# A change to a kernel

A Trainium2 kernel in raw Bass. Each change is traced through the code before it is run; then its result is given, and at the end why.

## The inputs

From the reference program:

~~~python
kernel_name = 'mk_recurrent_d4_jaxref_r8_4d6f2a'
~~~

The reference program's inputs, by name, type and shape:

~~~text
L0_attn_x: float32 [16, 256, 128]
L0_attn_Wq: float32 [128, 512]
L0_attn_Wk: float32 [128, 512]
L0_attn_Wv: float32 [128, 512]
L0_attn_betas: float32 [1, 8, 1, 64]
L0_attn_Wo: float32 [512, 128]
L0_ffn_W_fc: float32 [512, 128]
L0_ffn_ln_w: float32 [512]
L0_ffn_ln_b: float32 [512]
L0_ffn_W_proj: float32 [128, 512]
L1_attn_W_qkv: float32 [128, 384]
L1_attn_b_qkv: float32 [384]
L1_attn_W_proj: float32 [128, 128]
L1_attn_b_proj: float32 [128]
L1_ffn_router_kernel_DE: float32 [128, 8]
L1_ffn_kernel_gating_EDF: float32 [8, 128, 256]
L1_ffn_kernel_up_EDF: float32 [8, 128, 256]
L1_ffn_kernel_down_EFD: float32 [8, 256, 128]
L2_attn_Wq: float32 [128, 128]
L2_attn_bq: float32 [128]
L2_attn_Wk: float32 [128, 128]
L2_attn_bk: float32 [128]
L2_attn_Wv: float32 [128, 128]
L2_attn_bv: float32 [128]
L2_attn_Wo: float32 [128, 128]
L2_attn_bo: float32 [128]
L2_attn_beta: float32 [1]
L2_ffn_wg: float32 [128, 8]
L2_ffn_w1: float32 [8, 128, 512]
L2_ffn_b1: float32 [8, 512]
L2_ffn_w2: float32 [8, 512, 128]
L2_ffn_b2: float32 [8, 128]
L3_attn_in_proj_w: float32 [512, 128]
L3_attn_conv_w: float32 [256, 4]
L3_attn_conv_b: float32 [256]
L3_attn_x_proj_w: float32 [96, 256]
L3_attn_dt_proj_w: float32 [256, 64]
L3_attn_dt_proj_b: float32 [256]
L3_attn_A_log: float32 [256, 16]
L3_attn_D: float32 [256]
L3_attn_out_proj_w: float32 [128, 256]
L3_ffn_Wq: float32 [128, 128]
L3_ffn_bq: float32 [128]
L3_ffn_Wk: float32 [128, 128]
L3_ffn_bk: float32 [128]
L3_ffn_Wv: float32 [128, 128]
L3_ffn_bv: float32 [128]
L3_ffn_Wo: float32 [128, 128]
L3_ffn_bo: float32 [128]
L3_ffn_Wg: float32 [128, 8]
L3_ffn_bg: float32 [8]
L3_ffn_W1: float32 [8, 128, 512]
L3_ffn_b1: float32 [8, 512]
L3_ffn_W2: float32 [8, 512, 128]
L3_ffn_b2: float32 [8, 128]
L3_ffn_g1: float32 [128]
L3_ffn_be1: float32 [128]
L3_ffn_g2: float32 [128]
L3_ffn_be2: float32 [128]
~~~

## The kernel

This version passes the check below. Parts that the changes do not touch are left out, as marked.

~~~python
from contextlib import ExitStack
import concourse.bass as bass
from concourse import mybir
ALU = mybir.AluOpType
ACT = mybir.ActivationFunctionType
AX = mybir.AxisListType.X
F32 = mybir.dt.float32
P = 128
NSEQ, T, D = 16, 256, 128
TILES = T // P
LN_EPS = 1e-5
LAYERS = 4
# ... lines 13 to 19 left out
ROWS = 32
GR = ROWS // HD1
def later(n):
    return not isinstance(n, int) or n > 0
# ... lines 24 to 27 left out
def layer_norm_buffers(nc, ctx, c):
    c.stats = ctx.enter_context(nc.sbuf_tensor("ln_stats", [P, TILES, 6], F32))
    c.meanvar = ctx.enter_context(nc.sbuf_tensor("ln_meanvar", [P, TILES, 2], F32))
# ... lines 31 to 33 left out
    c.xn = ctx.enter_context(nc.sbuf_tensor("xn", [P, TILES, D], F32))
# ... lines 35 to 38 left out
    before = nc.snapshot_sems()
# ... lines 40 to 42 left out
class NormSems:
    def __init__(self, sem, name):
        self.var_ready = sem(name + "_var_ready")
        self.rstd_ready = sem(name + "_rstd_ready")
# ... lines 47 to 56 left out
def norm_power(nc, c, s, m):
    nc.gpsimd.wait_ge(s.var_ready, m + 1)
    nc.gpsimd.tensor_tensor(c.rstd[:, :], c.var_eps[:, :], c.minus_half[:, 0:TILES], ALU.pow).then_inc(s.rstd_ready, 1)
def norm_apply(nc, c, s, m, first):
    nc.vector.wait_ge(s.rstd_ready, m + 1)
# ... lines 62 to 64 left out
        done = nc.vector.tensor_scalar(c.xn[:, a, :], c.x[:, 2 * m + a, :], c.meanvar[:, a, 0:1],
                                       c.rstd[:, a:a + 1], ALU.subtract, ALU.mult)
# ... lines 67 to 70 left out
        done = nc.tensor.transpose(bank[:, a * P:(a + 1) * P], c.xn[:, a, :], c.ident[:, :])
# ... lines 72 to 87 left out
SG = 4
# ... lines 89 to 111 left out
def route_exp(nc, r, n):
    nc.scalar.wait_ge(r.shifted, n + 1)
    nc.scalar.activation(r.logits[:, :, :], r.logits[:, :, :], ACT.Exp).then_inc(r.exped, 1)
# ... lines 115 to 138 left out
def setup(nc, ctx, ctx01, A, c):
    def sb_all(name, shape):
        return ctx.enter_context(nc.sbuf_tensor(name, shape, F32))
    def sb(name, shape):
        return ctx01.enter_context(nc.sbuf_tensor(name, shape, F32))
# ... lines 144 to 154 left out
    c.same_head = sb_all("same_head", [P, 3, P])
# ... lines 156 to 190 left out
    with ExitStack() as tmp:
        wfc = tmp.enter_context(nc.sbuf_tensor("wfc", [P, F0 // P, D], F32))
        wproj = tmp.enter_context(nc.sbuf_tensor("wproj", [P, F0], F32))
        ones = tmp.enter_context(nc.sbuf_tensor("ones", [P, P], F32))
# ... lines 195 to 200 left out
        def _(sp):
# ... lines 202 to 235 left out
            sp.dma_start(c.x2_sorted.rearrange("(t p) d -> p t d", p=P),
                         c.x[:, TILES * NSEQ:TILES * NSEQ + 1, :].to_broadcast([P, TILES * NSEQ + RT2, D])).then_inc(c.x2_zeroed, 16)
            sp.dma_start(c.y2_sorted[TRASH2:, :].rearrange("(a p) d -> p a d", p=P),
                         c.x[:, TILES * NSEQ:TILES * NSEQ + 1, :].to_broadcast([P, RT2, D])).then_inc(c.w2_loaded, 16)
# ... lines 240 to 292 left out
        def _(pe):
            pe.wait_ge(consts_made, 1)
            pe.wait_ge(abs_sums, 1)
            nc.tensor.matmul(bank[2][:, 0:2], ones[:, :], sums[:, :], start=True, stop=True).then_inc(totals, 1)
# ... lines 297 to 301 left out
def layer0(nc, c):
    with ExitStack() as ctx:
        def sb(name, shape):
            return ctx.enter_context(nc.sbuf_tensor("a0_" + name, shape, F32))
        def sem(name):
            return layer_semaphore(nc, "l0_" + name)
        bank = [ctx.enter_context(nc.psum_tensor(f"l0_bank{i}", [P, 512], F32)) for i in range(8)]
        hid_bank, dot_bank, mem_bank, proj_bank = bank[0:2], bank[2:4], bank[4:6], bank[6:8]
        qk = sb("qk", [P, NCH0, 2, T])
# ... lines 311 to 323 left out
        rden = sb("rden", [P, 2, TILES, HALF0])
# ... lines 325 to 327 left out
        attT = sb("attT", [P, TILES, NCH0, P])
# ... lines 329 to 340 left out
        v_in_psum = sem("v_in_psum")
        v_taken = sem("v_taken")
# ... lines 343 to 370 left out
        def _(pe):
            def turn_x(m):
                if later(m):
                    pe.wait_ge(mem_taken, 2 * m)
                norm_transpose(nc, c, s, m, proj_bank[0])
            def project_qk(m, j):
                if j == 0:
                    pe.wait_ge(xnT_copied, m + 1)
                else:
                    pe.wait_ge(qk_copied, NCH0 * m + j - 1 if j >= 2 else NCH0 * m) if later(m) or j >= 2 else None
                cols = slice(j * P, (j + 1) * P)
                b = proj_bank[(j + 1) % 2]
                nc.tensor.matmul(b[:, 0:T], c.wq0[:, cols], c.xnT[:, :], start=True, stop=True)
                nc.tensor.matmul(b[:, T:2 * T], c.wk0[:, cols], c.xnT[:, :],
                                 start=True, stop=True).then_inc(qk_in_psum, 1)
            def project_v(m, a):
                pe.wait_ge(qk_copied, NCH0 * m + 3 + a)
                nc.tensor.matmul(proj_bank[(a + 1) % 2][:, :], c.xnT[:, a * P:(a + 1) * P], c.wv0[:, :],
                                 start=True, stop=True).then_inc(v_in_psum, 1)
            pe.sem_inc(mem_taken, 1)
            pe.sem_inc(dot_taken, 1)
            pe.sem_inc(sz_taken, TILES)
            turn_x(0)
            for j in range(NCH0):
                project_qk(0, j)
            for a in range(TILES):
                project_v(0, a)
            with pe.Fori(0, NSEQ) as n:
                def own_scores():
                    for odd in range(2):
                        rows = slice(DK0 * odd, DK0 * odd + DK0)
                        for ag in range(AG):
                            a, pair = divmod(ag, H0 // 2)
                            for g in range(P // SEG):
                                t0 = a * P + g * SEG
                                done = nc.tensor.matmul(
                                    dot_bank[odd][g * SEG:(g + 1) * SEG, ag * SEG:(ag + 1) * SEG],
                                    qk[rows, pair, 0, t0:t0 + SEG], qk[rows, pair, 1, t0:t0 + SEG],
# ... lines 409 to 427 left out
                def memory_out(hd):
                    if hd == 0:
                        pe.wait_ge(v_taken, TILES * n + TILES)
# ... lines 431 to 471 left out
                def project_out(a):
# ... lines 473 to 476 left out
                    for j in range(NCH0):
                        done = nc.tensor.matmul(mem_bank[a][:, D:2 * D], attT[:, a, j, :], c.wo0[:, j, :],
# ... lines 479 to 503 left out
                for j in range(NCH0):
                    project_qk(n + 1, j)
                for a in range(TILES):
                    turn_attention(a)
                for a in range(TILES):
                    project_v(n + 1, a)
                    project_out(a)
        @block.scalar
        def _(act):
            def copy_qk(m, j):
                if later(m) and j == 0:
                    act.wait_ge(scores_in_psum, 2 * m)
                act.wait_ge(qk_in_psum, NCH0 * m + j + 1)
                nc.scalar.activation(qk[:, j, :, :].rearrange("p a t -> p (a t)"), proj_bank[(j + 1) % 2][:, :],
                                     ACT.Copy).then_inc(qk_copied, 1)
            def exp_low(m, j):
                act.wait_ge(low_ready, NCH0 * m + j + 1)
                nc.scalar.activation(low[:, j % 2, :], low[:, j % 2, :], ACT.Exp).then_inc(low_exp, 1)
# ... lines 522 to 527 left out
            with act.Fori(0, NSEQ) as n:
                def copy_hT(a):
                    act.wait_ge(hT_in_psum, TILES * n + a + 1)
                    for j in range(KF):
                        done = nc.scalar.activation(hT[:, a, j, :], mem_bank[a][:, j * P:(j + 1) * P], ACT.Identity,
                                                    bias=c.lnb0[:, j:j + 1], scale=c.lnw0[:, j:j + 1])
                    done.then_inc(hT_copied, 1)
                def copy_attT(a):
                    act.wait_ge(attT_in_psum, TILES * n + a + 1)
                    nc.scalar.activation(attT[:, a, :, :].rearrange("p c t -> p (c t)"), mem_bank[a][:, :],
                                         ACT.Copy).then_inc(attT_copied, 1)
                def half_tanh(a):
                    act.wait_ge(sz_in_psum, TILES * n + a + 1)
                    nc.scalar.activation(th[:, a, :], mem_bank[a][:, 0:D], ACT.Tanh, scale=0.5).then_inc(th_ready, 1)
                for a in range(TILES):
                    act.wait_ge(shifted_ready, TILES * n + a + 1)
                    rows = shifted[:, a, :, :].rearrange("p h k -> p (h k)")
                    nc.scalar.activation(rows, rows, ACT.Exp, scale=DK0 ** -0.5).then_inc(exp_ready, 1)
# ... lines 546 to 571 left out
        def _(dve):
# ... lines 573 to 577 left out
            def take_low(m, j):
                dve.wait_ge(qk_copied, NCH0 * m + j + 1)
                v.tensor_scalar(low[:, j % 2, :], qk[:, j, :, :].rearrange("p a t -> p (a t)"), 0.0, None,
                                ALU.min).then_inc(low_ready, 1)
            def elu_plus_1(m, j):
                dve.wait_ge(low_exp, NCH0 * m + j + 1)
                v.scalar_tensor_tensor(
                    out=pos[:, j, :, :].rearrange("p a t -> p (a t)"),
                    in0=qk[:, j, :, :].rearrange("p a t -> p (a t)"), scalar=0.0,
# ... lines 587 to 599 left out
            with dve.Fori(0, NSEQ) as n:
                def take_v(a):
                    dve.wait_ge(v_in_psum, TILES * n + a + 1)
                    b = proj_bank[(a + 1) % 2]
                    v.tensor_tensor(vdot[:, a, :], b[:, :], c.gate1m[:, :], ALU.mult)
                    v.tensor_tensor(vmem[:, a, :, 0:DK0], b[:, :].rearrange("p (h v) -> p h v", h=H0),
                                    c.gate[:, :].rearrange("p (h v) -> p h v", h=H0), ALU.mult).then_inc(v_taken, 1)
# ... lines 607 to 616 left out
                def share_memory(half):
                    dve.wait_ge(mem_used, H0 * n + (half + 1) * HALF0)
                    banks = proj_bank if half == 0 else hid_bank
                    mem = [b[:, 0:HALF0 * W0].rearrange("p (h v) -> p h v", v=W0) for b in banks]
                    for a in range(TILES):
                        v.reciprocal(rden[:, half, a, :], mem[a][:, :, DK0])
                    v.drain()
                    for a in range(TILES):
                        done = v.tensor_tensor(part[:, half, a, :, :], mem[a][:, :, 0:DK0],
                                               bcast(rden[:, half, a, :], DK0), ALU.mult)
                    done.then_inc(mem_taken, 1)
                def combine(half):
                    lo, heads = half * HALF0 * DK0, slice(half * HALF0, (half + 1) * HALF0)
                    col = (1 - half) * HALF0 * DK0
# ... lines 631 to 634 left out
                    if half == 1:
                        done.then_inc(dot_taken, 1)
                    v.drain()
                    for a in range(TILES):
                        done = v.tensor_tensor(att[:, a, lo:lo + HALF0 * DK0].rearrange("p (h v) -> p h v", v=DK0),
                                               part[:, half, a, :, :], part2[:, a, :, :], ALU.add)
                    if half == 1:
# ... lines 642 to 668 left out
                v.reciprocal(recip[:, :, :].rearrange("p a h -> p (a h)"),
# ... lines 670 to 701 left out
def layer1(nc, c):
    with ExitStack() as ctx:
        def sb(name, shape, dtype=F32):
            return ctx.enter_context(nc.sbuf_tensor("b1_" + name, shape, dtype))
        def sem(name):
            return layer_semaphore(nc, "l1_" + name)
# ... lines 708 to 763 left out
        s_in_psum = sem("s_in_psum")
# ... lines 765 to 772 left out
        def _(pe):
# ... lines 774 to 783 left out
            def route(m):
                pe.wait_ge(read[2], PERB * m + 1)
                for a in range(TILES):
                    done = nc.tensor.matmul(bank[2][:, a * E1:(a + 1) * E1], c.xnT[:, a * P:(a + 1) * P],
                                            c.router1[:, :], start=True, stop=True)
                done.then_inc(logits_in_psum, 1)
            for i in range(8):
                pe.sem_inc(read[i], 1)
# ... lines 792 to 795 left out
            route(0)
            with pe.Fori(0, NSEQ) as n:
# ... lines 798 to 863 left out
                route(n + 1)
# ... lines 865 to 872 left out
                done.then_inc(s_in_psum, 1)
        @block.scalar
        def _(act):
            act.wait_ge(zeroed, 1)
            norm_copy(nc, c, s, 0, bank[5], read[5])
            with act.Fori(0, NSEQ) as n:
                def tanh_gate(k):
                    act.wait_ge(hidden_in_psum, CH * n + k + 1)
                    nc.scalar.activation(th[:, k % 2, :], bank[5 + k % 2][:, 0:T], ACT.Tanh, scale=0.5)\
                        .then_inc(th_ready, 1)
                def exp_scores(h):
                    act.wait_ge(read[1 + h % 2], PERB * n + h // 2 + 3)
                    for a, cols in enumerate((slice(0, P), slice(P, 3 * P))):
                        done = nc.scalar.activation(neg[:, h % RP, cols], neg[:, h % RP, cols], ACT.Exp,
                                                    bias=nmax[:, h % RP, a:a + 1], scale=-1.0,
# ... lines 888 to 903 left out
                for i in range(GR):
                    nc.scalar.activation(qT[:, i, :], bank[0][:, 0:T], ACT.Copy, scale=c.row_mask[:, i:i + 1])\
# ... lines 906 to 908 left out
                for k in range(H1 + 2):
# ... lines 910 to 913 left out
                    if k == 0:
                        act.wait_ge(diff_ready, n + 1)
                        nc.scalar.activation(ediff[:, :], diff[:, :], ACT.Exp).then_inc(ediff_ready, 1)
# ... lines 917 to 921 left out
                nc.scalar.activation(th_z[:, :, :], acc[:, :, :], ACT.Tanh, scale=0.5).then_inc(th_z_ready, 1)
# ... lines 923 to 930 left out
        def _(dve):
# ... lines 932 to 962 left out
            with dve.Fori(0, NSEQ) as n:
# ... lines 964 to 1000 left out
                for k in range(H1):
# ... lines 1002 to 1008 left out
                    if k == 0:
# ... lines 1010 to 1012 left out
                        nc.vector.reciprocal(first[:, :], ediff1[:, :])
# ... lines 1014 to 1036 left out
                nc.vector.reciprocal(recip[:, :, :], total[:, :, :])
# ... lines 1038 to 1046 left out
                dve.wait_ge(s_in_psum, n + 1)
                nc.vector.tensor_tensor(s_out[:, :, :], bank[0][:, 0:TILES * D].rearrange("p (a d) -> p a d", d=D),
                                        c.bproj1[:, :].unsqueeze(1).to_broadcast([P, TILES, D]), ALU.add)\
# ... lines 1050 to 1057 left out
def l2_memory(nc, ctx, c):
# ... lines 1059 to 1062 left out
    c.gate_all2 = ctx.enter_context(nc.sbuf_tensor("l2_gate_all", [P, NTK], F32))
    c.slot_all2 = ctx.enter_context(nc.sbuf_tensor("l2_slot_all", [P, NTK], mybir.dt.uint32))
def l2_attention(nc, c):
    with ExitStack() as ctx:
        def sb(name, shape, dtype=F32):
            return ctx.enter_context(nc.sbuf_tensor("c2_" + name, shape, dtype))
        def sem(name):
            return layer_semaphore(nc, "l2_" + name)
        RB, RT = RB2, RT2
        ROUND = 2 * RB
        assert NSEQ == 2 * ROUND
        turn_bank, lg_bank, cnt_bank, qk_bank, v_bank, att_bank, den_bank, s_bank = (
            ctx.enter_context(nc.psum_tensor(f"l2_{k}_bank", [P, 512], F32))
            for k in ("turn", "lg", "cnt", "qk", "v", "att", "den", "s"))
        ones = sb("ones", [P, T])
        wT = sb("wT", [P, 4, P])
        proj = sb("proj", [P, 4, P])
        brow = sb("brow", [P, 4, P])
        bcol = sb("bcol", [P, 4])
        nbeta = sb("nbeta", [P, 1])
        xn = sb("xn", [P, ROUND, TILES, D])
        xnT = sb("xnT", [P, 2, T])
        qk = sb("qk", [P, 2, 2, T])
# ... lines 1086 to 1091 stand in the diff
        most, total, top, recip, place, gate = (sb(k, [P, RT]) for k in ("most", "total", "top", "recip", "place", "gate"))
        order = sb("order", [P, RT, E2])
        mask = sb("mask", [P, RT + 1, E2])
        rank_e = sb("rank_e", [P, RT, E2])
        rank, fits, where = (sb(k, [P, RT]) for k in ("rank", "fits", "where"))
        slot = sb("slot", [P, 2, RT], mybir.dt.uint32)
        seen = sb("seen", [P, E2])
        from_end = sb("from_end", [P, E2])
        trash = sb("trash", [P, RT])
        var_ready = sem("var_ready")
        rstd_ready = sem("rstd_ready")
        xn_ready = sem("xn_ready")
        xnT_in_psum = sem("xnT_in_psum")
        xnT_ready = sem("xnT_ready")
# ... lines 1106 to 1110 left out
        logits_in_psum = sem("logits_in_psum")
        logits_taken = sem("logits_taken")
        logits_exped = sem("logits_exped")
        mask_ready = sem("mask_ready")
        count_in_psum = sem("count_in_psum")
        count_taken = sem("count_taken")
        qk_in_psum = sem("qk_in_psum")
        qk_exped = sem("qk_exped")
        qk_ready = sem("qk_ready")
        v_in_psum = sem("v_in_psum")
# ... lines 1121 to 1126 stand in the diff
        s_taken = sem("s_taken")
        slots_ready = sem("slots_ready")
        scattered = sem("scattered")
        xn_free = sem("xn_free")
        trash_loaded = sem("trash_loaded")
        act_step = sem("act_step")
        pool_step = sem("pool_step")
        block = ctx.enter_context(nc.Block())
        @block.sync
        def _(sp):
# ... lines 1137 to 1142 left out
        def _(pe):
# ... lines 1144 to 1148 left out
            for i in range(4):
                done = nc.tensor.transpose(v_bank[:, i * P:(i + 1) * P], brow[:, i, :], c.ident[:, :])
            done.then_inc(biases_turned, 1)
            def turn(m, q):
                pe.wait_ge(xn_ready, m + 1)
                if later(m):
                    pe.wait_ge(xnT_ready, m)
                for a in range(TILES):
                    done = nc.tensor.transpose(turn_bank[:, a * P:(a + 1) * P], xn[:, q, a, :], c.ident[:, :])
                done.then_inc(xnT_in_psum, 1)
            def route(m, q, batch):
                pe.wait_ge(xnT_ready, m + 1)
                if q % RB == 0 and later(m):
                    pe.wait_ge(logits_taken, batch)
                for a in range(TILES):
                    t = TILES * (q % RB) + a
# ... lines 1165 to 1177 stand in the diff
                    done = nc.tensor.matmul(v_bank[:, i * T:(i + 1) * T], proj[:, 2 + i, :], xnT[:, q % 2, :],
                                            start=True, stop=True)
# ... lines 1180 to 1202 stand in the diff
                                         mask[:, :, :].rearrange("p t e -> p (t e)"), start=True, stop=False)
                        for t in range(RT):
                            done = nc.tensor.matmul(cnt_bank[:, (t + 1) * E2:(RT + 1) * E2], ones[:, 0:P],
# ... lines 1206 to 1217 stand in the diff
            nc.scalar.activation(c.beta[:, :], c.beta[:, :], ACT.Exp).then_inc(beta_exp, 1)
            def copy_xnT(m, q):
                act.wait_ge(xnT_in_psum, m + 1)
# ... lines 1221 to 1234 stand in the diff
                act.wait_ge(s_in_psum, m + 1)
                act.sem_inc(act_step, 1)
                nc.scalar.activation(c.s_all2[:, bass.ds(TILES * m, TILES), :],
                                     s_bank[:, 0:TILES * D].rearrange("p (a d) -> p a d", d=D), ACT.Copy)\
                    .then_inc(s_taken, 1)
            load_exp_ln(nc)
            copy_xnT(0, 0)
# ... lines 1242 to 1255 stand in the diff
            def power(m):
# ... lines 1257 to 1276 stand in the diff
        def _(dve):
            v = nc.vector
            dve.wait_ge(trash_loaded, 16)
            v.memset(seen[:, :], 0.0)
            v.memset(ones[:, :], 1.0)
            v.memset(mask[:, RT, :], 0.0)
            v.tensor_scalar(from_end[:, :], c.iota8[:, :], -float(E2), None, ALU.add)
            dve.sem_inc(count_taken, 1)
            dve.sem_inc(xn_free, 1)
            dve.sem_inc(qcum_ready, 1)
            dve.wait_ge(weights_turned, 1)
            v.tensor_copy(wT[:, :, :], qk_bank[:, :].rearrange("p (i d) -> p i d", i=4))
            v.drain()
            for dst, src in ((proj, [wT[:, i, :] for i in range(3)]),
# ... lines 1291 to 1304 left out
            for i in range(4):
                col = v_bank[:, i * P:i * P + 1]
                if i < 2:
                    v.tensor_scalar(bcol[:, i:i + 1], col, nbeta[:, 0:1], None, ALU.mult)
                else:
                    v.tensor_copy(bcol[:, i:i + 1], col)
            v.drain().then_inc(attention_ready, 2)
            def stats_one(m):
                for a in range(TILES):
                    v.bn_stats(c.stats[:, a, :], c.x[:, TILES * m + a, :])
            def stats_two():
                for a in range(TILES):
                    v.bn_aggr(c.meanvar[:, a, :], c.stats[:, a, :])
            def stats_three():
                v.tensor_scalar(c.var_eps[:, :], c.meanvar[:, :, 1], LN_EPS, None, ALU.add).then_inc(var_ready, 1)
            def stats(m):
                stats_one(m)
                v.drain()
                stats_two()
# ... lines 1324 to 1330 stand in the diff
                done.then_inc(xn_ready, 1)
            def shift_logits(n):
                rows = lg_bank[:, 0:RT * E2].rearrange("p (t e) -> p t e", e=E2)
                dve.wait_ge(logits_in_psum, n + 1)
                v.tensor_reduce(most[:, :], rows, AX, ALU.max)
                v.drain()
                v.tensor_tensor(logits[:, :, :], rows, bcast(most[:, :], E2), ALU.subtract).then_inc(logits_taken, 1)
            def find_best(batch):
                dve.wait_ge(logits_exped, batch + 1)
# ... lines 1340 to 1343 left out
                v.reciprocal(recip[:, :], total[:, :])
                v.drain()
                v.scalar_tensor_tensor(out=order[:, :, :], in0=order[:, :, :], scalar=-float(E2),
                                       in1=c.iota8[:, :].unsqueeze(1).to_broadcast([P, RT, E2]),
# ... lines 1348 to 1352 left out
                v.tensor_tensor(mask[:, 0:RT, :], from_end[:, :].unsqueeze(1).to_broadcast([P, RT, E2]),
                                bcast(place[:, :], E2), ALU.is_equal).then_inc(mask_ready, 1)
            def find_slots(batch, half):
                dve.wait_ge(count_in_psum, batch + 1)
                v.tensor_tensor(rank_e[:, :, :], cnt_bank[:, 0:RT * E2].rearrange("p (t e) -> p t e", e=E2),
                                seen[:, :].unsqueeze(1).to_broadcast([P, RT, E2]), ALU.add)
                v.drain()
                v.tensor_tensor(rank_e[:, :, :], rank_e[:, :, :], mask[:, 0:RT, :], ALU.mult)
                v.tensor_tensor(seen[:, :], seen[:, :], cnt_bank[:, RT * E2:(RT + 1) * E2], ALU.add)\
                    .then_inc(count_taken, 1)
                v.drain()
                v.tensor_reduce(rank[:, :], rank_e[:, :, :], AX, ALU.add)
                v.drain()
                v.tensor_scalar(fits[:, :], rank[:, :], float(CAP2), None, ALU.is_le)
                v.scalar_tensor_tensor(out=where[:, :], in0=place[:, :], scalar=float(CAP2), in1=rank[:, :],
                                       op0=ALU.mult, op1=ALU.add)
                v.drain()
                v.scalar_tensor_tensor(out=where[:, :], in0=where[:, :], scalar=float(E2 * CAP2 - 1),
                                       in1=trash[:, :], op0=ALU.add, op1=ALU.subtract)
                v.tensor_tensor(c.gate_all2[:, bass.ds(RT * batch, RT)], gate[:, :], fits[:, :], ALU.mult)
                v.drain()
                v.tensor_tensor(where[:, :], where[:, :], fits[:, :], ALU.mult)
                v.drain()
                v.tensor_tensor(where[:, :], where[:, :], trash[:, :], ALU.add)
# ... lines 1377 to 1420 stand in the diff
            return ctx.enter_context(nc.sbuf_tensor("c2e_" + name, shape, dtype))
        def sem(name):
            return layer_semaphore(nc, "l2e_" + name)
        NT = NSEQ * T // TPB
        KF = F2 // P
        XB = 4
        turn_bank = [ctx.enter_context(nc.psum_tensor(f"c2e_turn{i}", [P, 512], F32)) for i in range(2)]
        hid_bank = [ctx.enter_context(nc.psum_tensor(f"c2e_hid{i}", [P, KF, T], F32)) for i in range(2)]
        y_bank = [ctx.enter_context(nc.psum_tensor(f"c2e_y{i}", [P, 512], F32)) for i in range(2)]
# ... lines 1430 to 1443 left out
        def _(sp):
            def rows(dram, t):
                return dram[TPB * t:TPB * (t + 1), :].rearrange("(a p) d -> p a d", p=P)
            for t in range(NT):
                if t >= XB:
                    sp.wait_ge(xgT_in_psum, t - XB + 1)
                sp.dma_start(xg[:, t % XB, :, :], rows(c.x2_sorted, t)).then_inc(xg_loaded[t % XB], 16)
# ... lines 1451 to 1460 left out
        def _(pe):
            def turn(t):
                pe.wait_ge(xg_loaded[t % XB], 16 * (t // XB + 1))
                if t >= 2:
                    pe.wait_ge(xgT_ready, t - 1)
                for a in range(TILES):
                    done = nc.tensor.transpose(turn_bank[t % 2][:, a * P:(a + 1) * P], xg[:, t % XB, a, :], c.ident[:, :])
                done.then_inc(xgT_in_psum, 1)
# ... lines 1469 to 1488 left out
            turn(0)
            turn(1)
            up(0)
            for t in range(NT):
                if t + 2 < NT:
                    turn(t + 2)
# ... lines 1495 to 1510 left out
        def _(dve):
# ... lines 1512 to 1519 left out
            for t in range(NT):
# ... lines 1521 to 1526 left out
                nc.vector.tensor_tensor(yo[:, t % 2, :, :], y_bank[t % 2][:, 0:TILES * D].rearrange("p (a d) -> p a d", d=D),
                                        c.b22[:, e, :].unsqueeze(1).to_broadcast([P, TILES, D]), ALU.add)\
                    .then_inc(yo_ready, 1)
def l2_combine(nc, c):
    with ExitStack() as ctx:
        G = 4
        NGR = TILES * NSEQ // G
        YB = 4
        def sb(name, shape, dtype=F32):
            return ctx.enter_context(nc.sbuf_tensor("c2c_" + name, shape, dtype))
        def sem(name):
            return layer_semaphore(nc, "l2c_" + name)
# ... lines 1539 to 1546 left out
        def _(pool):
            for g in range(NGR):
                if g >= YB:
                    pool.wait_ge(z_ready, g - YB + 1)
                for i in range(G):
                    nc.gpsimd.indirect_dma_start(yg[:, g % YB, i, :], None, c.y2_sorted,
                                                 bass.IndirectOffsetOnAxis(ap=c.slot_all2[:, G * g + i:G * g + i + 1], axis=0))\
                        .then_inc(yg_loaded[g % YB], 16)
        @block.scalar
        def _(act):
            for g in range(NGR):
# ... lines 1558 to 1560 left out
                for i in range(G):
                    t = G * g + i
                    done = nc.scalar.activation(z[:, g % 2, i, :], yg[:, g % YB, i, :], ACT.Silu,
                                                scale=c.gate_all2[:, t:t + 1])
                done.then_inc(z_ready, 1)
        @block.vector
        def _(dve):
            v = nc.vector
            for g in range(NGR):
                tiles = slice(G * g, G * (g + 1))
                v.tensor_tensor(c.s_all2[:, tiles, :], c.s_all2[:, tiles, :],
                                c.w2["bo"][:, :].unsqueeze(1).to_broadcast([P, G, D]), ALU.add)
                dve.wait_ge(z_ready, g + 1)
                v.drain()
                v.tensor_tensor(z[:, g % 2, :, :], z[:, g % 2, :, :], c.s_all2[:, tiles, :], ALU.mult)
                v.drain()
                v.tensor_tensor(c.x[:, tiles, :], c.x[:, tiles, :], z[:, g % 2, :, :], ALU.add).then_inc(closed, 1)
def layer3_weights(nc, ctx, A, c):
    def sb(name, shape):
        return ctx.enter_context(nc.sbuf_tensor("w3_" + name, shape, F32))
# ... lines 1581 to 1610 left out
def layer3(nc, c):
    w = c.w3
    with ExitStack() as ctx:
        def sb(name, shape, dtype=F32):
            return ctx.enter_context(nc.sbuf_tensor("d3_" + name, shape, dtype))
        def sem(name):
            return layer_semaphore(nc, "l3_" + name)
# ... lines 1618 to 1633 left out
        xn = sb("xn2", [P, 2, TILES, D])
# ... lines 1635 to 1660 left out
        qk = sb("qk", [P, TILES, 2, H3, ROWS])
# ... lines 1662 to 1668 left out
        resid = c.xn
        x1 = sb("x1", [P, TILES, D])
        x1T = yT
        rows = acc = c.same_head[:, 0:TILES, :]
        s_out, th_z, u = yT[:, :].rearrange("p (a d) -> p a d", d=D), x1, y
        stats = sb("stats", [P, TILES, 6])
# ... lines 1675 to 1691 left out
        xnT_ready = sem("xnT_ready")
# ... lines 1693 to 1714 left out
        rstd_ready = sem("rstd_ready")
# ... lines 1716 to 1750 left out
        s_in_psum = sem("s_in_psum")
        s_taken = sem("s_taken")
# ... lines 1753 to 1756 left out
        def _(pe):
            wqkv = w.qkv[:, :, :].rearrange("p i d -> p (i d)")
            def turn_x(m, par):
                pe.wait_ge(s.xn_ready, m + 1)
                for a in range(TILES):
                    done = nc.tensor.transpose(bank[:, 5, a * P:(a + 1) * P], xn[:, par, a, :], c.ident[:, :])
# ... lines 1763 to 1789 left out
            def turn_heads(i, banks):
                for j in range(NBLK):
                    for a in range(TILES):
                        cols = slice(j % 2 * T + a * P, j % 2 * T + (a + 1) * P)
                        done = nc.tensor.transpose(banks[:, j // 2, cols],
                                                   qk[:, a, i, GR * j:GR * (j + 1), :].rearrange("p h w -> p (h w)"),
# ... lines 1796 to 1827 left out
            def out_rows(m):
# ... lines 1829 to 1833 left out
                done.then_inc(s_in_psum, 1)
# ... lines 1835 to 1859 left out
            pe.wait_ge(xnT_ready, 1)
# ... lines 1861 to 1866 left out
            with pe.Fori(0, NSEQ // 4) as m:
                for q in range(4):
                    n, par = 4 * m + q, q % 2
                    def heads_out(blk):
                        pe.wait_ge(probs_ready, HP * n + 2 * blk + 2)
                        if blk == 2:
                            pe.wait_ge(s_taken, n + 1)
# ... lines 1874 to 1915 left out
                    pe.wait_ge(xnT_ready, n + 2)
# ... lines 1917 to 1962 left out
        def _(act):
            v = nc.scalar
            def copy_xnT(m):
                act.wait_ge(s.xnT_in_psum, m + 1)
                v.activation(xnT, bank[:, 5, 0:T], ACT.Copy).then_inc(xnT_ready, 1)
# ... lines 1968 to 1984 left out
            def copy_xdbl(m):
                act.wait_ge(xdbl_in_psum, m + 1)
                if later(m):
                    act.wait_ge(bc_stored, 16 * m)
                v.activation(xdbl[:, :], bank[0:XD, 2, 0:T], ACT.Copy).then_inc(xdbl_ready, 1)
            def log_part(m, j):
# ... lines 1991 to 1993 left out
                v.activation(dneg[:, :, :], dneg[:, :, :], ACT.Exp)
                v.drain()
                v.activation(dneg[:, :, :], dneg[:, :, :], ACT.Ln, bias=1.0).then_inc(dlog_ready, 1)
            def decays(m, g, i):
# ... lines 1998 to 2001 left out
                for k in range(SG):
                    done = v.activation(dA[i][:, g % (NG - 1), k, 1:T], delta[:, i, 1:T], ACT.Exp,
                                        scale=negA[:, i, SG * g + k:SG * g + k + 1])
                done.then_inc(dA_ready, 1)
            def exp_scores(n, p):
# ... lines 2007 to 2009 left out
                v.activation(probs[:, p % PS, :, :], back[:, 2 * (p % 2):2 * (p % 2) + 2, :], ACT.Exp,
                             scale=float(HD3) ** -0.5).then_inc(probs_ready, 1)
# ... lines 2012 to 2016 left out
            v.activation(negA[:, :, :], w.A_log[:, :, :], ACT.Exp).then_inc(a_exp, 1)
            copy_xnT(0)
# ... lines 2019 to 2027 left out
            with act.Fori(0, NSEQ // 4) as m:
                for q in range(4):
# ... lines 2030 to 2039 left out
                    for p in range(2, HP):
                        exp_scores(n, p)
                        if p == 6:
                            copy_xnT(n + 1)
# ... lines 2044 to 2068 left out
                    v.activation(th_z[:, :, :], rows[:, :, :], ACT.Tanh, scale=0.5).then_inc(th_z_ready, 1)
                    for p in range(2):
                        exp_scores(n + 1, p)
                    act.wait_ge(s_in_psum, n + 1)
                    v.activation(s_out[:, :, :], bank[:, 7, 0:TILES * D].rearrange("p (a d) -> p a d", d=D), ACT.Copy)\
                        .then_inc(s_taken, 1)
        @block.gpsimd
        def _(pool):
            wide_bo = w.bo[:, :].unsqueeze(1).to_broadcast([P, TILES, D])
            def residual(m, par):
                pool.wait_ge(s.xn_ready, m + 1)
                pool.wait_ge(rows_ready, m + 1)
                nc.gpsimd.tensor_tensor(resid[:, :, :], xn[:, par, :, :], wide_bo, ALU.add).then_inc(resid_ready, 1)
            def inner_power(count):
                pool.wait_ge(var_ready, count)
                nc.gpsimd.tensor_tensor(rstd[:, :], var_eps[:, :], c.minus_half[:, 0:TILES], ALU.pow)\
                    .then_inc(rstd_ready, 1)
# ... lines 2086 to 2088 left out
            with pool.Fori(0, NSEQ // 4) as m:
                for q in range(4):
                    n, par = 4 * m + q, q % 2
                    def add_group(g):
                        pool.wait_ge(cstate_ready, NG * n + g + 1)
                        pool.sem_inc(pool_step, 1)
                        if g > 1:
                            pool.wait_ge(group_added, 16 * CI * ((NG - 1) * n + g - 1))
                            pool.sem_inc(pool_step, 1)
# ... lines 2098 to 2107 left out
                    pool.sem_inc(pool_step, 1)
# ... lines 2109 to 2139 left out
        def _(dve):
# ... lines 2141 to 2145 left out
            v.memset(qk[:, :, :, :, :], 0.0)
            v.drain()
            v.memset(vaug[:, :, :, HD3:HD3 + 1], 1.0)
            v.memset(qk[:, :, 1, :, HD3:QK], 1.0)
            dve.sem_inc(rows_ready, 1)
            dve.sem_inc(acc_taken, 2)
            dve.sem_inc(b2_taken, 1)
            dve.sem_inc(s_taken, 1)
            dve.sem_inc(down_in_psum, 2)
# ... lines 2155 to 2161 left out
            def norm_rows(m, par):
                dve.wait_ge(s.rstd_ready, m + 1)
                for a in range(TILES):
                    done = v.tensor_scalar(xn[:, par, a, :], c.x[:, 2 * m + a, :], c.meanvar[:, a, 0:1],
# ... lines 2166 to 2233 left out
            def inner_apply(out, weight, bias, count):
                dve.wait_ge(rstd_ready, count)
# ... lines 2236 to 2268 left out
            with dve.Fori(0, NSEQ // 4) as m:
                for q in range(4):
                    n, par = 4 * m + q, q % 2
                    def scan(g, i):
                        dve.wait_ge(dA_ready, CI * NG * n + CI * g + i + 1)
                        group = st[i][:, SG * g:SG * (g + 1), :].rearrange("p m t -> p (m t)")
                        done = v.tensor_tensor_scan(group, dA[i][:, g % (NG - 1), :, :].rearrange("p m t -> p (m t)"),
                                                    group, 0.0, ALU.mult, ALU.add)
                        if g == 0:
                            done.then_inc(scanned, 1)
# ... lines 2279 to 2382 left out
                    dve.wait_ge(s_taken, n + 2)
# ... lines 2384 to 2399 left out
def program(nc, A, out):
    with ExitStack() as ctx:
        c = Core()
        c.A = A
        c.x2_sorted, c.y2_sorted = (nc.dram_tensor(k, (TRASH2 + RT2 * P, D), F32, kind="Internal").ap()
# ... lines 2405 to 2455 left out
~~~

## The check

Each version is built for the chip and then run in the instruction-level simulator with its race detector on. The run must end, and the outputs must be finite and agree with the reference within bounds. A version can fail by a data race, a semaphore race, a deadlock, NaN or inf, wrong values, a read of memory that it has not written, or a refusal by the build. The simulator fills memory that was never written with NaN and refuses most reads of bytes that still belong to an earlier tile. The race detector takes semaphore waits and drains, with what follows from them, as order. Queue order serves between TensorE's matmuls and transposes, except in the row-tile case below; on another engine it does not order a compute instruction's write after an earlier compute instruction's read, whatever the distance. It also counts as data races, when nothing orders them, two engines on one PSUM bank and 32-partition quadrant, reads included; two matmuls from different row tiles of one tiling mode into one bank and quadrant; and two Pool instructions in which different Q7 cores both read or both write the same 16 partitions, the cores being counted from each operand's start partition. A wait on an engine's compute instruction covers its earlier compute instructions. Most reads of SBUF or PSUM bytes last written under another tensor's name are refused, padding included.

## Change 1, to the kernel above

~~~diff
--- before.py
+++ after.py
@@ -1086,6 +1086,7 @@
         kvk = sb("kvk", [P, 2, T])
         cum = sb("cum", [P, 3, T])
         qcum = sb("qcum", [P, 3, T])
+        lden = sb("lden", [P, T])
         rden = sb("rden", [P, T])
         attT = sb("attT", [P, T])
         logits = sb("logits", [P, RT, E2])
@@ -1121,6 +1122,7 @@
         v_taken = sem("v_taken")
         qcum_ready = sem("qcum_ready")
         den_in_psum = sem("den_in_psum")
+        rden_ready = sem("rden_ready")
         att_in_psum = sem("att_in_psum")
         attT_ready = sem("attT_ready")
         s_in_psum = sem("s_in_psum")
@@ -1165,13 +1167,15 @@
                     done = nc.tensor.matmul(lg_bank[:, t * E2:(t + 1) * E2], xnT[:, q % 2, a * P:(a + 1) * P],
                                             c.wg2[:, :], start=True, stop=True)
                 done.then_inc(logits_in_psum, 1)
-            def project(m, q):
+            def project_qk(m, q):
+                pe.wait_ge(xnT_ready, m + 1)
                 if later(m):
                     pe.wait_ge(qk_exped, m)
                 for i in range(2):
                     done = nc.tensor.matmul(qk_bank[:, i * T:(i + 1) * T], proj[:, i, :], xnT[:, q % 2, :],
                                             start=True, stop=True)
                 done.then_inc(qk_in_psum, 1)
+            def project_v(m, q):
                 if later(m):
                     pe.wait_ge(v_taken, m)
                 for i in range(2):
@@ -1180,23 +1184,37 @@
                 done.then_inc(v_in_psum, 1)
             turn(0, 0)
             pe.wait_ge(attention_ready, 1)
-            pe.wait_ge(xnT_ready, 1)
-            project(0, 0)
+            project_qk(0, 0)
             route(0, 0, 0)
+            project_v(0, 0)
+            turn(1, 1)
+            project_qk(1, 1)
+            route(1, 1, 0)
+            project_v(1, 1)
+            def attend(m):
+                pe.wait_ge(qcum_ready, m + 2)
+                nc.tensor.matmul(den_bank[:, 0:T], c.same_head[:, 2, :], qcum[:, 2, :],
+                                 start=True, stop=True).then_inc(den_in_psum, 1)
+                nc.tensor.matmul(att_bank[:, 0:T], c.same_head[:, 0, :], qcum[:, 0, :], start=True, stop=False)
+                nc.tensor.matmul(att_bank[:, 0:T], c.same_head[:, 1, :], qcum[:, 1, :], start=False, stop=True)\
+                    .then_inc(att_in_psum, 1)
+            attend(0)
             with pe.Fori(0, NSEQ // ROUND) as m:
                 for q in range(ROUND):
                     n, batch = ROUND * m + q, 2 * m + q // RB
-                    turn(n + 1, (q + 1) % ROUND)
-                    pe.wait_ge(xnT_ready, n + 2)
-                    project(n + 1, (q + 1) % ROUND)
-                    route(n + 1, (q + 1) % ROUND, 2 * m + (q + 1) // RB)
-                    pe.wait_ge(qcum_ready, n + 2)
-                    nc.tensor.matmul(den_bank[:, 0:T], c.same_head[:, 2, :], qcum[:, 2, :],
-                                     start=True, stop=True).then_inc(den_in_psum, 1)
-                    nc.tensor.matmul(att_bank[:, 0:T], c.same_head[:, 0, :], qcum[:, 0, :], start=True, stop=False)
-                    nc.tensor.matmul(att_bank[:, 0:T], c.same_head[:, 1, :], qcum[:, 1, :], start=False, stop=True)\
-                        .then_inc(att_in_psum, 1)
-                    if q % RB == RB - 1:
+                    ahead = (q + 2) % ROUND
+                    turn(n + 2, ahead)
+                    project_qk(n + 2, ahead)
+                    route(n + 2, ahead, 2 * m + (q + 2) // RB)
+                    project_v(n + 2, ahead)
+                    pe.wait_ge(attT_ready, n + 1)
+                    pe.wait_ge(s_taken, n + 1)
+                    for a in range(TILES):
+                        done = nc.tensor.matmul(s_bank[:, a * D:(a + 1) * D], attT[:, a * P:(a + 1) * P],
+                                                wT[:, 3, :], start=True, stop=True)
+                    done.then_inc(s_in_psum, 1)
+                    attend(n + 1)
+                    if q % RB == RB - 2:
                         pe.wait_ge(mask_ready, batch + 1)
                         pe.wait_ge(count_taken, batch + 1)
                         nc.tensor.matmul(cnt_bank[:, 0:(RT + 1) * E2], c.until[:, :],
@@ -1206,12 +1224,6 @@
                                                     mask[:, t, :].unsqueeze(1).to_broadcast([P, RT - t, E2]),
                                                     start=False, stop=(t == RT - 1))
                         done.then_inc(count_in_psum, 1)
-                    pe.wait_ge(attT_ready, n + 1)
-                    pe.wait_ge(s_taken, n + 1)
-                    for a in range(TILES):
-                        done = nc.tensor.matmul(s_bank[:, a * D:(a + 1) * D], attT[:, a * P:(a + 1) * P],
-                                                wT[:, 3, :], start=True, stop=True)
-                    done.then_inc(s_in_psum, 1)
         @block.scalar
         def _(act):
             act.wait_ge(c.w2_loaded, c.W2_ALL)
@@ -1221,14 +1233,16 @@
                 nc.scalar.activation(xnT[:, q % 2, :], turn_bank[:, 0:T], ACT.Copy).then_inc(xnT_ready, 1)
             def exp_qk(m, q):
                 act.wait_ge(qk_in_psum, m + 1)
-                if later(m):
+                if later(m - 1):
                     act.wait_ge(qcum_ready, m)
                 for i in range(2):
                     done = nc.scalar.activation(qk[:, q % 2, i, :], qk_bank[:, i * T:(i + 1) * T], ACT.Exp,
                                                 bias=bcol[:, i:i + 1], scale=nbeta[:, 0:1])
                 done.then_inc(qk_exped, 1)
+            def log_qk(q):
                 act.drain()
                 nc.scalar.activation(qk[:, q % 2, :, :], qk[:, q % 2, :, :], ACT.Ln, bias=1.0)
+            def share_qk(q):
                 act.drain()
                 nc.scalar.activation(qk[:, q % 2, :, :], qk[:, q % 2, :, :], ACT.Exp, scale=-1.0).then_inc(qk_ready, 1)
             def take_s(m):
@@ -1242,14 +1256,26 @@
             act.wait_ge(attention_ready, 1)
             act.sem_inc(s_taken, 1)
             exp_qk(0, 0)
+            log_qk(0)
+            share_qk(0)
+            copy_xnT(1, 1)
+            exp_qk(1, 1)
+            log_qk(1)
+            share_qk(1)
             with act.Fori(0, NSEQ // ROUND) as m:
                 for q in range(ROUND):
                     n, batch = ROUND * m + q, 2 * m + q // RB
-                    if q % RB == RB - 1:
+                    act.wait_ge(den_in_psum, n + 1)
+                    nc.scalar.activation(lden[:, :], den_bank[:, 0:T], ACT.Ln)
+                    if q % RB == RB - 2:
                         act.wait_ge(logits_taken, batch + 1)
                         nc.scalar.activation(logits[:, :, :], logits[:, :, :], ACT.Exp).then_inc(logits_exped, 1)
-                    copy_xnT(n + 1, q + 1)
-                    exp_qk(n + 1, q + 1)
+                    act.drain()
+                    nc.scalar.activation(rden[:, :], lden[:, :], ACT.Exp, scale=-1.0).then_inc(rden_ready, 1)
+                    copy_xnT(n + 2, q)
+                    exp_qk(n + 2, q)
+                    log_qk(q)
+                    share_qk(q)
                     take_s(n)
         @block.gpsimd
         def _(pool):
@@ -1257,20 +1283,28 @@
                 pool.wait_ge(var_ready, m + 1)
                 nc.gpsimd.tensor_tensor(c.rstd[:, :], c.var_eps[:, :], c.minus_half[:, 0:TILES], ALU.pow)\
                     .then_inc(rstd_ready, 1)
-            power(0)
-            power(1)
+            for i in range(3):
+                power(i)
             pool.wait_ge(c.x2_zeroed, 16)
             with pool.Fori(0, NSEQ // ROUND) as m:
                 for q in range(ROUND):
                     n, batch = ROUND * m + q, 2 * m + q // RB
-                    power(n + 2)
+                    def scatter(tiles):
+                        for t in tiles:
+                            nc.gpsimd.indirect_dma_start(
+                                c.x2_sorted, bass.IndirectOffsetOnAxis(ap=slot[:, q // RB, t:t + 1], axis=0),
+                                xn[:, RB * (q // RB) + t // TILES, t % TILES, :], None).then_inc(scattered, 16)
                     if q % RB == RB - 1:
                         pool.wait_ge(slots_ready, batch + 1)
                         pool.sem_inc(pool_step, 1)
-                        for t in range(RT):
-                            nc.gpsimd.indirect_dma_start(
-                                c.x2_sorted, bass.IndirectOffsetOnAxis(ap=slot[:, q // RB, t:t + 1], axis=0),
-                                xn[:, RB * (q // RB) + t // TILES, t % TILES, :], None).then_inc(scattered, 16)
+                        scatter(range(2))
+                    power(n + 3)
+                    if q % RB == RB - 1:
+                        scatter(range(2, RT))
+                    if q == ROUND - 2:
+                        pool.wait_ge(scattered, 16 * RT * batch)
+                        pool.sem_inc(xn_free, 1)
+                    if q == ROUND - 1:
                         pool.wait_ge(scattered, 16 * RT * (batch + 1))
                         pool.sem_inc(xn_free, 1)
         @block.vector
@@ -1324,7 +1358,8 @@
                 v.drain()
                 stats_three()
             def apply(m, q):
-                dve.wait_ge(rstd_ready, m + 1)
+                if isinstance(m, int) and m < 2:
+                    dve.wait_ge(rstd_ready, m + 1)
                 for a in range(TILES):
                     done = v.tensor_scalar(xn[:, q, a, :], c.x[:, TILES * m + a, :], c.meanvar[:, a, 0:1],
                                            c.rstd[:, a:a + 1], ALU.subtract, ALU.mult)
@@ -1377,44 +1412,61 @@
                 v.drain()
                 v.tensor_copy(slot[:, half, :], where[:, :]).then_inc(slots_ready, 1)
                 v.tensor_copy(c.slot_all2[:, bass.ds(RT * batch, RT)], where[:, :])
+            def take_kv(m, q):
+                dve.wait_ge(qk_ready, m + 1)
+                dve.wait_ge(v_in_psum, m + 1)
+                for i in range(2):
+                    done = v.scalar_tensor_tensor(out=kvk[:, i, :], in0=v_bank[:, i * T:(i + 1) * T],
+                                                  scalar=bcol[:, 2 + i:3 + i], in1=qk[:, q % 2, 1, :],
+                                                  op0=ALU.add, op1=ALU.mult)
+                done.then_inc(v_taken, 1)
+            def scan(m, q, i):
+                v.tensor_tensor_scan(cum[:, i, :], ones[:, :], kvk[:, i, :] if i < 2 else qk[:, q % 2, 1, :], 0.0,
+                                     ALU.mult, ALU.add)
+            def times_q(q):
+                v.tensor_tensor(qcum[:, :, :], cum[:, :, :], qk[:, q % 2, 0, :].unsqueeze(1).to_broadcast([P, 3, T]),
+                                ALU.mult).then_inc(qcum_ready, 1)
             stats(0)
             apply(0, 0)
             v.drain()
             stats(1)
+            apply(1, 1)
+            v.drain()
+            stats(2)
+            take_kv(0, 0)
+            v.drain()
+            for i in range(3):
+                scan(0, 0, i)
+            v.drain()
+            times_q(0)
             with dve.Fori(0, NSEQ // ROUND) as m:
                 for q in range(ROUND):
                     n, batch, half = ROUND * m + q, 2 * m + q // RB, q // RB
-                    closing = q % RB == RB - 1
+                    two, three = (n + k if q + k <= ROUND else ROUND + (q + k) % ROUND for k in (2, 3))
+                    closing = q % RB == RB - 2
                     if closing:
-                        shift_logits(n)
+                        shift_logits(n + 1)
                         dve.wait_ge(xn_free, batch + 1)
-                    apply(n + 1, (q + 1) % ROUND)
-                    dve.wait_ge(qk_ready, n + 1)
-                    dve.wait_ge(v_in_psum, n + 1)
-                    for i in range(2):
-                        done = v.scalar_tensor_tensor(out=kvk[:, i, :], in0=v_bank[:, i * T:(i + 1) * T],
-                                                      scalar=bcol[:, 2 + i:3 + i], in1=qk[:, q % 2, 1, :],
-                                                      op0=ALU.add, op1=ALU.mult)
-                    done.then_inc(v_taken, 1)
-                    stats_one(n + 2 if q < ROUND - 1 else ROUND + 1)
+                    dve.wait_ge(rstd_ready, n + 3)
+                    apply(two, (q + 2) % ROUND)
+                    stats_one(three)
+                    take_kv(n + 1, q + 1)
                     v.drain()
-                    for i in range(3):
-                        v.tensor_tensor_scan(cum[:, i, :], ones[:, :], kvk[:, i, :] if i < 2 else qk[:, q % 2, 1, :], 0.0,
-                                             ALU.mult, ALU.add)
                     stats_two()
+                    if q % RB == RB - 1:
+                        find_slots(batch, half)
+                        v.drain()
+                    scan(n + 1, q + 1, 0)
+                    scan(n + 1, q + 1, 1)
+                    stats_three()
+                    scan(n + 1, q + 1, 2)
+                    dve.wait_ge(rden_ready, n + 1)
+                    dve.wait_ge(att_in_psum, n + 1)
+                    v.tensor_tensor(attT[:, :], att_bank[:, 0:T], rden[:, :], ALU.mult).then_inc(attT_ready, 1)
                     v.drain()
-                    v.tensor_tensor(qcum[:, :, :], cum[:, :, :], qk[:, q % 2, 0, :].unsqueeze(1).to_broadcast([P, 3, T]),
-                                    ALU.mult).then_inc(qcum_ready, 1)
-                    stats_three()
+                    times_q(q + 1)
                     if closing:
                         find_best(batch)
-                    dve.wait_ge(den_in_psum, n + 1)
-                    v.reciprocal(rden[:, :], den_bank[:, 0:T])
-                    v.drain()
-                    dve.wait_ge(att_in_psum, n + 1)
-                    v.tensor_tensor(attT[:, :], att_bank[:, 0:T], rden[:, :], ALU.mult).then_inc(attT_ready, 1)
-                    if closing:
-                        find_slots(batch, half)
 def l2_experts(nc, c):
     with ExitStack() as ctx:
         def sb(name, shape, dtype=F32):
~~~

### Trace

1. Hunks in order.
 - SBUF: `lden` [P,T]. Semaphore: `rden_ready`.
 - PE: `project` splits into `project_qk` and `project_v`. Sequences run two ahead; `attend` covers `den_bank`, `att_bank`; the count matmuls move to `q % RB == RB - 2`, and the s matmuls move before `attend(n + 1)`.
 - ACT: 1/den becomes Ln, drain, Exp(-x) into `rden`. `exp_qk` waits under `later(m - 1)`. Its Ln and final Exp become separate helpers.
 - Pool: three `power` calls in the prologue, `power(n + 3)` in the loop, the scatter split in two, `xn_free` increments at q == ROUND-2 and ROUND-1.
 - DVE: `apply` waits inside only for int m < 2. `take_kv`, `scan` and `times_q` become helpers; stats run three ahead, apply two, and closing work sits at RB-2.

2. Constants: NSEQ = 16 and `NSEQ == 2 * ROUND` give ROUND = 8, RB = 4, two trips of eight. `lden` adds 1 KiB per partition, which is small.

3. Are the indices legal? `two` at q = 6 gives n+2, which is 16 in trip 1 (tiles 32, 33). The earlier code read sequence 16 there too, through `apply(n + 1)` at q = 7. At q = 7 `two` is 8+1 = 9: right in trip 0, a dummy in trip 1. `three` at q = 5, 6, 7 gives n+3, 9, 10. These stay within c.x.

4. Is `qk[q % 2]` overwritten early? `exp_qk(n + 2)` waits `qcum_ready` n+2. With the initial 1, that means `times_q` of sequence n has finished, the last reader of that buffer. `exp_qk(1, 1)` skips the wait and writes the fresh buffer 1. This closes.

5. Is `xnT` overwritten early? `copy_xnT(n + 2)` waits `xnT_in_psum` n+3, raised by a transpose issued after `project_v(n)`. The Trainium skill says matmuls complete in program order, so readers of that half are done.

6. Banks.
 - `den_bank`: `attend(n + 1)` waits `qcum_ready` n+3, raised by `times_q` after the DVE wait on `rden_ready` n+1, hence after ACT's Ln has read the bank.
 - `att_bank`: the attT product precedes that same `times_q`.
 - `v_bank`: `project_v(n + 2)` waits `v_taken` n+2, which is `take_kv(n + 1)`.
 - `qk_bank`: `project_qk(n + 2)` waits `qk_exped` n+2.
 - `lg_bank`: at q = 2, `route` of batch 2m+1 waits `logits_taken` 2m+1, the shift of batch 2m.
 No overlap is found.

7. New SBUF traffic. `lden` is written by Ln, then `act.drain()` comes before Exp reads it; drains in `log_qk` and `share_qk` separate that read from the next Ln. `rden` of n is written after `den_in_psum` n+1, which follows `times_q(n)` and so the attT read for n-1. `attT` of n is written after `att_in_psum` n+1, whose matmuls follow the s matmuls of n-1. `qcum` is rewritten after that same `att_in_psum`. All close.

8. In the loop `stats_two()` writes `c.meanvar` and `stats_three()` reads it. On turns without `find_slots`, only two scans lie between and no drain. Is that stale? The Trainium skill, on VectorE, warns that a same-engine read right after a write can be stale, and that one intervening DVE op removed it in measurement. Two scans of 256 elements stand between. The check's distance clause names only a write after an earlier read. A data race here is possible but not shown. `c.var_eps` itself is safe: the loop's `rstd_ready` n+3 wait covers Pool's earlier read.

9. Does `xn_free` still arrive? DVE raises it to 1 in its prologue. At q = 2, trip 0: batch = 0, the wait is for 1, met. At q = 6, trip 0: `closing` is true because 6 % 4 = 2; batch = 0 + 6 // 4 = 1; `dve.wait_ge(xn_free, batch + 1)` needs 2. Pool's printed increments are only under `q == ROUND - 2` (q = 6) and `q == ROUND - 1` (q = 7), so the value 2 must come from Pool's q = 6.

10. What precedes Pool's increment at q = 6? First `power(n + 3)` = `power(9)`, with `pool.wait_ge(var_ready, m + 1)`, so `var_ready` >= 10. Only afterwards come `pool.wait_ge(scattered, 16 * RT * batch)` and `pool.sem_inc(xn_free, 1)`.

11. Who raises `var_ready` to 10? `stats(0)`, `stats(1)` and `stats(2)` give 3. Each DVE turn adds one through `stats_three()`: turn 0 gives 4, turn 5 gives 9, turn 6 gives 10. In turn 6 `stats_three()` stands after `dve.wait_ge(xn_free, batch + 1)`. So DVE waits at turn 6 for Pool's increment, and Pool waits at turn 6 for DVE's `stats_three`.

12. Can Pool run past `power(9)` some other way? The instruction queue is in order and the wait is on the Pool itself; the increment is a later `pool.sem_inc`. The q = 3 branch, where the old code raised `xn_free` after batch 0, now only scatters: `scatter(range(2))`, `power(n + 3)`, `scatter(range(2, RT))`. Nothing there touches `xn_free`. No other printed line increments it. The cycle is closed on every schedule.

13. Do earlier turns reach that point? At turn 3 Pool waits `slots_ready` 1, which comes from `find_slots` in DVE turn 3; that needs `count_in_psum` 1 from PE turn 2, which needs `mask_ready` from `find_best` at the end of DVE turn 2. This moves. In turn 3 DVE's `stats_three` follows `find_slots`, and Pool's `power(6)` follows the first two scatters, with no cycle. At turns 4 and 5 Pool runs only `power(7)` and `power(8)`, whose `var_ready` 8 and 9 arrive. At turn 6 the DVE passes `shift_logits(n + 1)`, since `route(7)` was issued in PE turn 5, and stops at `xn_free`.

14. PE then waits in `turn(n + 2)` for `xn_ready` 9, which needs the blocked `apply`; ACT waits for the copy. No engine can free the pair.

15. Ranking: the circular wait between DVE (`xn_free` >= 2) and Pool (`var_ready` >= 10) at turn 6 of trip 0 is certain. The undrained `meanvar` read of step 8 is earlier but only possible. The forecast is a hang.

Verdict before the run: it deadlocks (chance of passing: 3 in 100).

### Result

The version failed with a data race.

~~~text
RaceCondition: Single-core race (core 0)
READ(ln_meanvar) without proper synchronization with prior op WRITE(ln_meanvar) which is DVE instruction #3990, but this READ is only synchronized with DVE instructions through #3989.
Prior Instruction I-2767 : DVE BNStatsAggregate out=[dt.float32@ln_meanvar_set:[[4, 128], [1, 2]]] in=[dt.float32@ln_stats_set:[[12, 128], [1, 6]]] 
Current Instruction I-2771 : DVE TensorScalarPtr out=[dt.float32@ln_var_eps_set:[[2, 128], [1, 2]]] in=[dt.float32@ln_meanvar_set+1:[[4, 128], [2, 2]], 0.00001] op0=AluOpType.add reverse0=False op1=AluOpType.bypass reverse1=False apply_transpose=False is_tensor_scalar_addr=False is_scalar_tensor_tensor=False is_tensor_tensor_scan=False negate_second_output=False  update:S[l2_var_ready]++1
~~~

## Trying a fix

Step 8 found the race: DVE instruction #3990 is `stats_two()` writing `ln_meanvar`, and I-2771 is `stats_three()` reading it, synchronized only through #3989. The two scans supply no order, so a drain must. Steps 9 to 12 found a cycle behind it, broken by freeing `xn` before Pool's `power(n + 3)`.

~~~diff
--- before.py
+++ after.py
@@ -1299,10 +1299,10 @@
                         pool.sem_inc(pool_step, 1)
                         scatter(range(2))
+                    if q == ROUND - 2:
+                        pool.wait_ge(scattered, 16 * RT * batch)
+                        pool.sem_inc(xn_free, 1)
                     power(n + 3)
                     if q % RB == RB - 1:
                         scatter(range(2, RT))
-                    if q == ROUND - 2:
-                        pool.wait_ge(scattered, 16 * RT * batch)
-                        pool.sem_inc(xn_free, 1)
                     if q == ROUND - 1:
                         pool.wait_ge(scattered, 16 * RT * (batch + 1))
@@ -1459,4 +1459,5 @@
                     scan(n + 1, q + 1, 0)
                     scan(n + 1, q + 1, 1)
+                    v.drain()
                     stats_three()
                     scan(n + 1, q + 1, 2)
~~~

The drain orders both `bn_aggr` writes before the `c.meanvar` read on every turn. At q = 6 Pool now needs only scatters issued by turn 3, so `xn_free` reaches 2 before `power(9)` waits; q = 7 raises it to 3 for the next trip's q = 2, and the next q = 6 gets 4. No count or buffer changes. A further race in the reordered pipeline, hidden by this early stop, is the remaining risk; passing is more likely than not. Chance of passing: 82 in 100.

The patched version passed the check.

The run bears out both mends together: the race is gone and the version ends with good outputs; neither was run alone, nor on a chip. The patch cures both faults. Its drain also makes `stats_three()` and the third scan wait for two scans, and on `find_slots` turns, which already have drains, the new one orders nothing needed for `c.meanvar`. A drain right after `stats_two()` would serve without waiting for the scans.

## Why change 1 failed

Two rules decide. The check takes waits and drains as order and keeps its queue-order exception for TensorE, so instructions in between do not order a VectorE read after a VectorE write. Before change 1 the `v.drain()` ahead of the `qcum` product stood between `stats_two()` and `stats_three()`. For the second fault, an increment that a wait needs must not stand behind another wait which the waiting engine can satisfy only after it has passed its own; before, `xn_free` was raised at q = 3 and q = 7, each time four turns ahead of the `apply` that needed it.

The chip is unsettled on the race. The Trainium skill's VectorE page warns of stale same-engine reads after writes, yet measured one intervening DVE op removing them, on other pairs. The circular wait would hang a chip too.

The trace in hindsight. Step 8 reached the exact pair, then rated it "possible but not shown". It let a measurement about the chip bear on the detector, and took the distance clause, which speaks of a write after an earlier read, to leave a read after a write open. Turn 0 already runs without `find_slots`, so the race stops the run before turn 6. Step 15 put the stall first and forecast a hang, so the ranking was wrong, and so was "only possible" for the race, though it rightly called the read the earlier of the two.

The deadlock of steps 9 to 14 recounts correctly, but no run reached it: the race ended the first, and the patched version raises `xn_free` ahead of `power(n + 3)` and so lacks it. The pass fits that count but does not test it alone.

To carry over. When a change moves a VectorE producer or its consumer, check that a drain, or a wait that covers the producer, still lies between them on every branch. Intervening DVE instructions do not count as order for this detector, whatever the skill measured about staleness on the chip. A certain later hang does not outrank an earlier race: the first fault reached is the one reported.
